# A change to a kernel

A Trainium2 kernel in raw Bass. Each change is traced through the code before it is run; then its result is given, and at the end why.

## The inputs

From the reference program:

~~~python
kernel_name = 'mk_decoder_postln_d2_seqx_r8_7a09f6'
~~~

The reference program's inputs, by name, type and shape:

~~~text
x: float32 [64, 64, 128]
ctx_1024: float32 [64, 64, 128]
mask_BxS2_bk0: bool [64, 64]
L0_attn_w_qkv: float32 [128, 384]
L0_attn_w_proj: float32 [128, 128]
L0_attn_b_proj: float32 [128]
L0_xattn_Wq: float32 [128, 128]
L0_xattn_Wk: float32 [128, 128]
L0_xattn_Wv: float32 [128, 128]
L0_xattn_Wo: float32 [128, 128]
L0_xattn_bo: float32 [128]
L0_ffn_fast_b: float32 [16, 16]
L0_ffn_w_fc: float32 [512, 128]
L0_ffn_w_proj: float32 [128, 512]
L0_ffn_u: float32 [512, 16]
L0_ffn_v: float32 [16, 128]
L0_ffn_gate: float32 []
L1_attn_Wq: float32 [128, 2048]
L1_attn_Wk: float32 [128, 2048]
L1_attn_Wv: float32 [128, 2048]
L1_attn_Wo: float32 [1024, 128]
L1_attn_lq1: float32 [64]
L1_attn_lk1: float32 [64]
L1_attn_lq2: float32 [64]
L1_attn_lk2: float32 [64]
L1_xattn_g1: float32 [128]
L1_xattn_b1: float32 [128]
L1_xattn_g2: float32 [128]
L1_xattn_b2: float32 [128]
L1_xattn_Wq: float32 [128, 1024]
L1_xattn_Wkv: float32 [128, 2048]
L1_xattn_Wout: float32 [1024, 128]
L1_ffn_router_w: float32 [128, 8]
L1_ffn_w1: float32 [8, 128, 512]
L1_ffn_b1: float32 [8, 512]
L1_ffn_w2: float32 [8, 512, 128]
L1_ffn_b2: float32 [8, 128]
~~~

## The kernel

This version passes the check below. Parts that the changes do not touch are left out, as marked.

~~~python
from contextlib import ExitStack
import concourse.bass as bass
from concourse import mybir
F32 = mybir.dt.float32
BF16 = mybir.dt.bfloat16
I32 = mybir.dt.int32
U8 = mybir.dt.uint8
U32 = mybir.dt.uint32
ALU = mybir.AluOpType
ACT = mybir.ActivationFunctionType
AX = mybir.AxisListType
P = 128
B, S, D = 64, 64, 128
NPAIR = B * S // P
NI = 2 * NPAIR
# ... lines 16 to 19 left out
FF = 512
E, CAP = 8, 512
DUMP = E * CAP
REC = D + E + 1
VW = 2 * HD0 + 2
LAMBDA = 0.8
def wait(eng, sem, count):
    if not isinstance(count, int) or count > 0:
        eng.wait_ge(sem, count)
def bcast_rows(ap, rows=P):
    return bass.AP(ap.tensor, ap.offset, [[0, rows]] + list(ap.ap))
class Core:
# ... lines 32 to 39 left out
    def keep_busy(self, bank, count):
        wide = self.identb[:, None, :].to_broadcast([P, 4, P])
# ... lines 42 to 46 left out
    def sem(self, name, ctx=None):
        ctx = ctx or self.ctx
        handle = self.nc.alloc_semaphore(name)
        if ctx not in self.sems:
            self.sems[ctx] = []
            ctx.callback(self.give_back, ctx)
        self.sems[ctx].append(handle)
        return handle
# ... lines 55 to 74 left out
class Constants:
# ... lines 76 to 87 left out
    def gpsimd(self, pool):
        core, nc = self.core, self.nc
        pool.wait_ge(self.zeroed, 3)
        nc.gpsimd.affine_select(out=core.ident[:, :], in_=core.ident[:, :], compare_op=ALU.not_equal,
                                fill=1.0, base=0, pattern=[[-1, P]], channel_multiplier=1).then_inc(self.ident_done, 1)
        for b in range(2):
            half = core.causal[b * S:(b + 1) * S, :]
            pool.wait_ge(self.ident_done, 1)
            wait(pool, self.causal_done, b)
            nc.gpsimd.affine_select(out=half, in_=half, compare_op=ALU.is_ge, fill=NEG, base=0,
                                    pattern=[[-1, S]], channel_multiplier=1).then_inc(self.causal_done, 1)
class CausalHalves:
    def __init__(self, core, ctx, tag):
        L = S // 2
# ... lines 102 to 107 left out
    def fill(self, core, nc, dve):
        L = S // 2
# ... lines 110 to 128 left out
class LowHeads:
    def __init__(self, core, ctx, consts, x_in, kv_in, x_mid, x_out, self_loads, cross_loads, later):
# ... lines 131 to 135 left out
        def sem(name):
            return core.sem(f"low_{name}", ctx)
        self.wq, self.wk, self.wo = sb("wq", [P, 2, P]), sb("wk", [P, 2, P]), sb("wo", [P, 2, P])
        self.wv = sb("wv", [P, 2, 2, P])
# ... lines 140 to 144 left out
        self.xT = sb("xT", [P, 2, 2, P])
        self.qT = sb("qT", [P, 2, P])
        self.kT = sb("kT", [P, 2, P])
        self.v_blk = sb("v_blk", [P, 2, 2, H0 // 2, VW])
        self.k_diag = sb("k_diag", [P, 2, 4, P])
        self.prob = sb("prob", [P, 2, H0, S])
        self.probT = sb("probT", [P, 8, P])
# ... lines 152 to 163 left out
        self.wv_zeroed, self.flat_done, self.w_copied, self.head_done = (sem("wv_zeroed"), sem("flat_done"),
                                                                         sem("w_copied"), sem("head_done"))
        self.xt_done, self.xT_ready = sem("xt_done"), sem("xT_ready")
        self.k_done, self.q_done, self.v_done = sem("k_done"), sem("q_done"), sem("v_done")
# ... lines 168 to 172 left out
        self.t_done, self.pT_ready, self.av_done, self.onorm_done = (sem("t_done"), sem("pT_ready"), sem("av_done"),
                                                                     sem("onorm_done"))
# ... lines 175 to 226 left out
    def tensor(self, pe, between=None):
        core, nc = self.core, self.nc
        ps_qk, ps_tail = core.bank[0], core.bank[1]
        ps_t = [core.bank[2], core.bank[3]]
        ps_v, ps_x = ps_t[0], ps_tail[:, 2 * P:4 * P]
        ps_s = [core.bank[4 + g] for g in range(4)]
        L = S // 2
        ps_o = ps_tail[:, 0:VW * H0 // 2].rearrange("p (g e) -> p g e", e=VW)
        ps_oT, ps_out = ps_t[1][:, 0:P], ps_qk[:, 2 * P:3 * P]
        def cross_weights():
            pe.wait_ge(self.loads[1].loaded, self.loads[1].all)
            pe.wait_ge(self.xT_ready, 2)
# ... lines 239 to 241 left out
            last.then_inc(self.flat_done, 1)
        def scores(i, par, cross):
# ... lines 244 to 255 left out
            if cross:
                for half in range(2):
                    for g in range(4):
                        at = slice(32 * g, 32 * (g + 1))
                        cols = slice(half * S // 2, (half + 1) * S // 2)
                        last = nc.tensor.matmul(
                            ps_s[g][:, 0:4 * S].rearrange("p (h t) -> p h t", h=4)[:, :, cols],
                            self.masks.left[at, half, :, :, :].rearrange("p b f l -> p (b f l)"),
                            self.masks.right[at, half, None, :].to_broadcast([S // 2, 4, S // 2]), start=False,
                            stop=half == 1)
                        if half and g % 2:
                            last.then_inc(self.s_done, 1)
        def turn(i, par, c):
            wait(pe, self.exp_done, 2 * i - 1 + c)
            for hp in range(4):
                src = self.prob[:, 1 - par, 8 * c + 2 * hp:8 * c + 2 * hp + 2, :].rearrange("p h t -> p (h t)")
                last = nc.tensor.transpose(ps_t[c][:, hp * P:(hp + 1) * P], src, core.ident[:, :])
# ... lines 273 to 278 stand in the diff
                if isinstance(i, int) and i == -1:
                    pe.wait_ge(self.w_copied, 5)
                wait(pe, self.xT_ready, i + 2)
                wait(pe, self.qT_ready, i + 1)
                if on(-3):
                    wait(pe, self.z_done, i - 2)
                kv = self.xT[:, 1 - par, w, :]
                nc.tensor.matmul(ps_qk[:, P:2 * P], self.wk[:, w, :], kv, start=True, stop=True).then_inc(self.k_done, 1)
            if on(-2):
                wait(pe, self.pT_ready, 2 * i - 2)
                wait(pe, self.onorm_done, i - 1)
                nc.tensor.transpose(ps_oT, self.o_norm[:, par, :], core.ident[:, :]).then_inc(self.ot_done, 1)
            if on(2):
                cross = cr(2)
                wait(pe, self.x_loaded[par], 32 * (k + 2) - 8 * NPAIR if cross else 16 * (k + 2))
                wait(pe, self.xT_ready, i + 2)
                if on(-2):
                    wait(pe, self.onorm_done, i - 1)
# ... lines 297 to 301 left out
            if on(-1):
                wait(pe, self.v_ready, i + 1 if on(0) else NI)
                turn(i, par, 0)
            if on(-2):
# ... lines 306 to 308 left out
                nc.tensor.matmul(ps_out, self.oT[:, :], self.wo[:, int(cr(-2)), :], start=True, stop=True)\
                    .then_inc(self.out_done, 1)
            if on(-1):
                if on(-2):
                    wait(pe, self.oT_ready, i - 1)
                turn(i, par, 1)
            if on(1):
# ... lines 316 to 341 stand in the diff
        core, nc = self.core, self.nc
        ps_qk, ps_t = core.bank[0], [core.bank[2], core.bank[3]]
        ps_v, ps_x, ps_oT = ps_t[0], core.bank[1][:, 2 * P:4 * P], ps_t[1][:, 0:P]
        def exps(i, par, c):
            wait(act, self.sub_done, 2 * i + 1 + c)
            half = self.prob[:, par, 8 * c:8 * c + 8, :].rearrange("p h t -> p (h t)")
            nc.scalar.activation(half, half, ACT.Exp).then_inc(self.exp_done, 1)
        def slot(i, k, par, on, cr):
# ... lines 350 to 357 left out
            if on(2):
                wait(act, self.xt_done, i + 3)
                wait(act, self.v_done, i + 1)
                n = 2 if cr(2) else 1
                nc.scalar.activation(self.xT[:, par, 0:n, :].rearrange("p m t -> p (m t)"), ps_x[:, 0:n * P], ACT.Copy)\
                    .then_inc(self.xT_ready, 1)
            if on(-1):
                wait(act, self.av_done, i - 1)
                for c in range(2):
                    wait(act, self.t_done, 2 * i - 1 + c)
                    nc.scalar.activation(self.probT[:, 4 * c:4 * c + 4, :].rearrange("p h e -> p (h e)"), ps_t[c][:, :],
                                         ACT.Copy).then_inc(self.pT_ready, 1)
# ... lines 370 to 375 left out
            if on(1):
                wait(act, self.v_done, i + 2)
                wait(act, self.av_done, i)
# ... lines 379 to 387 left out
    def vector(self, dve, between=None):
        core, nc = self.core, self.nc
        ps_tail = core.bank[1]
        ps_o = ps_tail[:, 0:VW * H0 // 2].rearrange("p (g e) -> p g e", e=VW)
        ps_out = core.bank[0][:, 2 * P:3 * P]
        def take_weights(w, src, count):
            for dst, n in ((self.wq, 0), (self.wk, 1), (self.wo, 3)):
                nc.vector.tensor_copy(dst[:, w, :], src[n]).then_inc(self.w_copied, 1)
            dve.wait_ge(self.wv_zeroed, 1)
            for odd in range(2):
                nc.vector.tensor_copy(
                    self.wv[:, w, odd, :].rearrange("p (g o e) -> p g o e", o=2, e=HD0)[:, :, odd, :],
                    src[2].rearrange("p (g o e) -> p g o e", o=2, e=HD0)[:, :, odd, :]).then_inc(self.w_copied, 1)
# ... lines 401 to 403 left out
        def highest(i, par, c):
            half, top = views(par, c)
            wait(dve, self.s_done, 2 * i + 1 + c)
            nc.vector.tensor_reduce(top, half, AX.X, ALU.max).then_inc(self.max_done, 1)
        def shift(i, par, c):
            half, top = views(par, c)
# ... lines 410 to 412 left out
            nc.vector.tensor_tensor(self.prob[:, par, 8 * c:8 * c + 8, :].rearrange("p (g h) t -> p g h t", g=2), half,
                                    top[:, :, :, None].to_broadcast([P, 2, 4, S]), ALU.subtract).then_inc(self.sub_done, 1)
        def slot(i, k, par, on, cr):
            if on(-3):
                wait(dve, self.stats_done, i - 2)
            if on(-2):
                wait(dve, self.av_done, i - 1)
# ... lines 420 to 423 left out
            if on(-2):
                wait(dve, self.ot_done, i - 3)
                wait(dve, self.inv_done, i - 1)
                nc.vector.tensor_tensor(
# ... lines 428 to 430 left out
                    .to_broadcast([P, H0 // 2, 2, HD0]), ALU.mult).then_inc(self.onorm_done, 1)
# ... lines 432 to 440 left out
            if on(-2):
# ... lines 442 to 445 left out
                nc.vector.tensor_tensor(self.z[:, par, :], self.z[:, par, :], ps_out, ALU.add).then_inc(self.z_done, 1)
# ... lines 447 to 451 left out
        nc.vector.memset(self.wv[:, :, :, :], 0.0).then_inc(self.wv_zeroed, 1)
        both = self.v_blk[:, :, :, :, :].rearrange("p n b g e -> p (n b g) e")
        nc.vector.memset(both[:, :, 2 * HD0:VW], 0.0).then_inc(self.ones_done, 1)
        dve.wait_ge(self.ones_done, 1)
        for odd in range(2):
            nc.vector.memset(both[odd * S:(odd + 1) * S, :, 2 * HD0 + odd], 1.0).then_inc(self.ones_done, 1)
        self.consts.vector_bf16(dve)
        dve.wait_ge(self.head_done, 3)
        nc.vector.tensor_reduce(self.head_of[:, :], self.all_heads[:, :].rearrange("p (g j) -> p j g", j=4), AX.X, ALU.add)\
# ... lines 461 to 471 stand in the diff
        def slot(i, k, par, on, cr):
            if on(-2):
                if isinstance(i, int) and i == 2:
                    for loads in self.loads:
                        pool.wait_ge(loads.later_loaded, 16)
                wait(pool, self.res_loaded[par], 16 * k)
                wait(pool, self.y_done, i - 3)
                nc.gpsimd.tensor_tensor(self.z[:, par, :], self.x_res[:, par, :], self.bias_rows[int(cr(-2))][:, :], ALU.add)\
                    .then_inc(self.zb_done, 1)
            if on(1):
                wait(pool, self.s_done, 2 * i)
                wait(pool, self.kT_ready, i + 2)
                nc.gpsimd.tensor_tensor(self.k_diag[:, 1 - par, :, :],
                                        self.kT[:, 1 - par, None, :].to_broadcast([P, 4, P]),
                                        self.head_of[:, :, None].to_broadcast([P, 4, P]), ALU.mult)\
                    .then_inc(self.kd_ready, 1)
            if on(-3):
                wait(pool, self.veps_done, i - 2)
                nc.gpsimd.tensor_tensor(self.rstd[:, 1 - par, :], self.rstd[:, 1 - par, :], core.eps_pow[:, :], ALU.pow)\
                    .then_inc(self.rstd_done, 1)
            if on(-3):
                wait(pool, self.stored[1 - par], 16 * (k - 2 + par))
                wait(pool, self.rstd_done, i - 2)
                nc.gpsimd.tensor_tensor(self.y[:, 1 - par, :], self.z[:, 1 - par, :],
                                        self.mean_var[:, 1 - par, 0:1].to_broadcast([P, P]), ALU.subtract)\
                    .then_inc(self.yc_done, 1)
                wait(pool, self.yc_done, i - 2)
                nc.gpsimd.tensor_tensor(self.y[:, 1 - par, :], self.y[:, 1 - par, :],
                                        self.rstd[:, 1 - par, :].to_broadcast([P, P]), ALU.mult).then_inc(self.y_done, 1)
        self.consts.gpsimd(pool)
        pool.wait_ge(self.head_done, 1)
        pool.wait_ge(self.consts.causal_done, 2)
        nc.gpsimd.affine_select(out=self.all_heads[:, :], in_=self.all_heads[:, :], compare_op=ALU.is_ge, fill=0.0,
                                base=0, pattern=[[-HD0, H0]], channel_multiplier=1).then_inc(self.head_done, 1)
        pool.wait_ge(self.head_done, 2)
        nc.gpsimd.affine_select(out=self.all_heads[:, :], in_=self.all_heads[:, :], compare_op=ALU.is_ge, fill=0.0,
                                base=HD0 - 1, pattern=[[HD0, H0]], channel_multiplier=-1).then_inc(self.head_done, 1)
        pool.wait_ge(self.head_done, 4)
        self.slots(pool, slot, between)
def feed_forward_loads(core, ctx, w_fc, w_proj, u, v, fast_b, gate):
    NT, R = FF // P, u.shape[1]
# ... lines 513 to 519 left out
class FeedForwardWeights:
    def __init__(self, core, ctx, kept, loads):
        self.core, self.nc = core, core.nc
        self.ternary, self.low_rank = loads
        NT = FF // P
# ... lines 525 to 527 left out
        def sem(name):
            return core.sem(f"ffnw_{name}", ctx)
        self.w_hidden, self.w_out = sb("w_hidden", [P, FF]), core.sb("ffnw_w_out", [P, NT, P], F32, kept)
        self.sc, self.thr, self.nthr = sb("sc", [P, 2 * NT]), sb("thr", [P, 2 * NT]), sb("nthr", [P, 2 * NT])
        self.above, self.below = sb("above", [P, 2 * NT, P]), sb("below", [P, 2 * NT, P])
# ... lines 533 to 572 stand in the diff
            dve.wait_ge(self.low_rank.loaded, self.low_rank.all)
            nc.vector.scalar_tensor_tensor(out=self.w_hidden[:, :], in0=self.bank_lr[:, :],
# ... lines 575 to 580 stand in the diff
        def transposes(half):
            for t in range(NT):
                last = nc.tensor.transpose(self.bank_w[half][:, t * P:(t + 1) * P], self.ternary.tile["w"][:, half * NT + t, :],
                                           core.ident[:, :])
            last.then_inc(self.wt_done, 1)
        if i == NI:
            pe.wait_ge(low.sub_done, 2 * NI)
            pe.wait_ge(self.low_rank.loaded, self.low_rank.all)
            for t in range(NT):
# ... lines 590 to 596 stand in the diff
            nc.tensor.matmul(self.bank_m[0:R, 0:D], self.fbT[:, :], self.low_rank.tile["v"][:, :], start=True, stop=True)\
                .then_inc(self.m_done, 1)
            transposes(1)
        if i == NI + 2:
            pe.wait_ge(self.copied, 4)
            nc.tensor.matmul(self.bank_lr[:, :], self.m_sb[:, :], self.uT[:, :], start=True, stop=True).then_inc(self.lr_done, 1)
    def scalar(self, act, i, low):
        nc, R = self.nc, self.R
        NT = FF // P
        if i == NI:
# ... lines 607 to 610 left out
            nc.scalar.activation(self.above[:, 0:NT, :].rearrange("p t d -> p (t d)"), self.bank_w[0][:, :], ACT.Copy)\
# ... lines 612 to 618 left out
class FeedForward:
    GP = 2
    NG = NPAIR // 2
    def __init__(self, core, kept, x_in, x_out, weights, low):
        self.core, self.nc, self.x_in, self.x_out, self.weights, self.low = core, core.nc, x_in, x_out, weights, low
        GP, NT = self.GP, FF // P
        def sb(name, shape, dt=F32):
            return core.sb(f"ffn_{name}", shape, dt, kept)
        def sem(name):
            return core.sem(f"ffn_{name}")
        self.x = sb("x", [P, 4, GP, P])
        self.xT = sb("xT", [P, 2, GP * P])
# ... lines 631 to 641 left out
        self.xt_done, self.xT_ready, self.h_done, self.relu_done, self.sq_done, self.out_done = (
            sem("xt_done"), sem("xT_ready"), sem("h_done"), sem("relu_done"), sem("sq_done"), sem("out_done"))
# ... lines 644 to 661 left out
    def load(self, sp, g, m):
        GP = self.GP
        wait(sp, self.z_done, g - 3)
        for par in range(2):
            wait(sp, self.low.stored[par], 16 * (g + 1) + 8 * NPAIR)
# ... lines 667 to 684 left out
    def tensor(self, pe, between=None):
        core, nc, GP, NT = self.core, self.nc, self.GP, FF // P
        x, xT, r2, ps_x, ps_h, ps_out = self.x, self.xT, self.r2, self.ps_x, self.ps_h, self.ps_out
        w_hidden, w_out = self.weights.w_hidden, self.weights.w_out
        def slot(g, k, m, on):
            if on(1):
                wait(pe, self.x_loaded[(m + 1) % 4], 16 * (k + 1 + (m + 1) // 4))
                wait(pe, self.xT_ready, g + 1)
# ... lines 693 to 695 left out
            if on(0):
                wait(pe, self.xT_ready, g + 1)
                if isinstance(g, int) and g == 0:
                    pe.wait_ge(self.weights.ready, 1)
                    pe.wait_ge(self.low.pT_ready, 2 * NI)
# ... lines 701 to 712 left out
        pe.wait_ge(self.low.z_done, NI)
        self.slots(pe, slot, between)
        self.drain(pe, slot)
    def scalar(self, act, between=None, drain=False):
        nc, GP, NT = self.nc, self.GP, FF // P
        def slot(g, k, m, on):
            if on(1):
                wait(act, self.xt_done, g + 2)
                wait(act, self.h_done, NT * g)
                nc.scalar.activation(self.xT[:, (m + 1) % 2, :], self.ps_x[:, 0:GP * P], ACT.Copy).then_inc(self.xT_ready, 1)
# ... lines 723 to 733 left out
        nc, GP, NT = self.nc, self.GP, FF // P
# ... lines 735 to 771 left out
    def gpsimd(self, pool, between=None, drain=False):
        core, nc = self.core, self.nc
        def slot(g, k, m, on):
            if on(-1):
                wait(pool, self.veps_done, g)
                nc.gpsimd.tensor_tensor(self.rstd[:, (m + 1) % 2, :], self.rstd[:, (m + 1) % 2, :],
                                        core.eps_pow[:, :].to_broadcast([P, self.GP]), ALU.pow).then_inc(self.rstd_done, 1)
        if drain:
            self.drain(pool, slot)
        else:
            self.slots(pool, slot, between)
def first_layer(core, kept, x_in, kv_in, x_mid, x_out, x_end, loads, early, diff_inputs, lam):
    nc = core.nc
    with ExitStack() as ctx:
# ... lines 786 to 790 left out
        low = LowHeads(core, ctx, consts, x_in, kv_in, x_mid, x_out, self_loads, cross_loads, later)
        weights = FeedForwardWeights(core, ctx, kept, ffn_loads)
# ... lines 793 to 795 left out
        def _(sp):
            low.sync(sp, lambda i: ffn.sync_first(sp, i))
            ffn.sync(sp, lambda g: diff_inputs.sync(sp, g, ffn))
            for par in range(2):
                sp.wait_ge(low.stored[par], 16 * NPAIR)
        @block.tensor
        def _(pe):
            low.tensor(pe, lambda i: weights.tensor(pe, i, low))
            ffn.tensor(pe, lambda g: second.tensor(pe, g, low, weights))
            core.keep_busy(core.bank[5], 5)
        @block.scalar
        def _(act):
            low.scalar(act, lambda i: (weights.scalar(act, i, low), second.scalar_low(act, i)))
            ffn.scalar(act, lambda g: second.scalar(act, g))
        @block.vector
        def _(dve):
            low.vector(dve, lambda i: (weights.vector(dve, i, low), second.vector_low(dve, i)))
# ... lines 813 to 819 stand in the diff
    def __init__(self, core, ctx, tag, pairs_of_heads, w_q, w_k, w_v, w_o):
        self.raw = core.sb(f"{tag}_raw_qkv", [P, 3, pairs_of_heads, P], F32, ctx)
        self.wo = core.sb(f"{tag}_raw_o", [P, H1 // 2, D], F32, ctx)
        self.loaded = [core.sem(f"{tag}_w_loaded{n}") for n in range(3)]
# ... lines 824 to 848 left out
class DiffWeights:
    def __init__(self, core, ctx, early, inputs, lam):
        self.core, self.nc, self.early, self.inputs, self.lam = core, core.nc, early, inputs, lam
        def sb(name, shape):
            return core.sb(f"diffw_{name}", shape, F32, ctx)
        def sem(name):
            return core.sem(f"diffw_{name}", ctx)
# ... lines 856 to 870 left out
    def tensor(self, pe, g, low, ffn_weights):
        nc, flat, raw = self.nc, self.flat, self.early.raw
        for m in self.transposed.get(g, ()):
            n, q = m % 2, m // 2
            if m == 0:
                pe.wait_ge(low.z_done, NI)
# ... lines 877 to 911 left out
    def vector_low(self, dve, i):
        nc, lam_done, scale = self.nc, self.lam_done, self.vo_scale
        if i == NI - 4:
# ... lines 915 to 918 left out
            nc.vector.tensor_reduce(self.lam_dot[:, :], self.lam_prod[:, :, :], AX.X, ALU.add).then_inc(self.lam_dot_done, 1)
        if i == NI - 2:
# ... lines 921 to 924 left out
            nc.vector.tensor_scalar(scale[:, :], scale[:, :], LAMBDA, -1.0, ALU.add, ALU.mult).then_inc(lam_done, 1)
# ... lines 926 to 932 left out
    def gpsimd(self, pool, g):
        if g == 0:
            half = H1 // 2
            pool.wait_ge(self.lam_done, 3)
            pool.wait_ge(self.early.loaded[2], self.early.all)
            self.nc.gpsimd.tensor_tensor(self.inputs.wv2[:, :, :].rearrange("p t d -> p (t d)"),
                                         self.early.raw[:, 2, half:H1, :].rearrange("p t d -> p (t d)"),
                                         self.vo_scale[:, :].to_broadcast([P, half * P]), ALU.mult).then_inc(self.wv2_done, 1)
class LatentInputs:
# ... lines 942 to 948 left out
        def sem(name):
            return core.sem(f"lat_{name}")
# ... lines 951 to 1013 left out
    def gpsimd(self, pool, i):
        nc, r_const = self.nc, self.r_const
        if i == 0:
            pool.wait_ge(r_const, 4)
            nc.gpsimd.iota(self.order_i[:, :], pattern=[[-1, E]], base=E, channel_multiplier=0).then_inc(r_const, 1)
            pool.wait_ge(r_const, 5)
            nc.gpsimd.iota(self.dump_i[:, :], pattern=[[P, 1]], base=DUMP, channel_multiplier=1).then_inc(r_const, 1)
            pool.wait_ge(r_const, 6)
            nc.gpsimd.iota(self.token_i[:, :], pattern=[[P, 1]], base=B * S, channel_multiplier=-1).then_inc(r_const, 1)
            pool.wait_ge(r_const, 7)
            nc.gpsimd.affine_select(out=self.tri[:, :], in_=self.tri[:, :], compare_op=ALU.is_ge, fill=0.0, base=0,
                                    pattern=[[1, P]], channel_multiplier=-1).then_inc(r_const, 1)
# ... lines 1026 to 1040 left out
    def products(self, pe):
# ... lines 1042 to 1044 left out
        for u, (kind, q) in enumerate(self.prods):
            if u == 3:
                pe.wait_ge(self.score_copied, 2)
            for t in range(4):
                for par in range(2):
                    rows, hp = slice(par * HD1, (par + 1) * HD1), 4 * q + t
# ... lines 1051 to 1072 left out
        for u, par in ((2, 1), (3, 0), (3, 1)):
# ... lines 1074 to 1076 left out
def differential_attention_phase(core, ctx, x_in, x_out, cat_out, ctx_in, early, inputs, ffn, latent):
    nc = core.nc
    NH = 2 * H1
    HS = 8
    L = S // 2
    LO, WIDE = HS * L, 3 * HS * L
    with ExitStack() as own:
        def sb(name, shape, dt=F32):
            return core.sb(f"diff_{name}", shape, dt, ctx)
        def sem(name):
            return core.sem(f"diff_{name}", own)
        w_score, wv2 = inputs.w_score, inputs.wv2
        wv = [early.raw[:, 2, 0:H1 // 2, :], wv2[:, :, :]]
# ... lines 1090 to 1094 left out
        x_rep = sb("x_rep", [P, 2, D])
        xT = sb("xT", [P, P])
        keys = sb("keys", [P, 2, HS, P])
        prob, probT = sb("prob", [P, 2, WIDE]), sb("probT", [P, 2, WIDE])
# ... lines 1099 to 1105 left out
        ps_mix = core.bank[4:8]
# ... lines 1107 to 1111 left out
        xt_done, xT_ready = sem("xt_done"), sem("xT_ready")
# ... lines 1113 to 1144 left out
        def _(sp):
# ... lines 1146 to 1149 left out
            def load_rep(i):
                for b in range(2):
                    src = x_in[bass.ds(i, 1), b * S:(b + 1) * S, :].rearrange("o (th p) d -> p (o th) d", p=L)
                    for qi in range(2):
                        at = (2 * b + qi) * L
                        sp.dma_start(x_rep[at:at + L, :, :], src).then_inc(rep_loaded, 16)
# ... lines 1156 to 1182 left out
        def _(pe):
# ... lines 1184 to 1189 left out
            def key_bank(n, d, k, ready, count):
                wait(pe, ready, count)
                for j in range(4):
                    for at in strips:
                        last = nc.tensor.matmul(ring[(k + d) % 2][at, j * P:(j + 1) * P],
                                                w_score[:, H1 * (k // 2) + HS * d + 4 * (k % 2) + j, at], xT[:, :],
                                                start=True, stop=True)
                last.then_inc(k_done, 1)
            def mixes(n, d):
                pe.wait_ge(pT_done, n + 1)
                wait(pe, mix_act, 2 * n)
                wait(pe, mix_dve, 2 * n)
# ... lines 1202 to 1212 stand in the diff
                pe.wait_ge(mix_dve, 2 * (n + 1))
                for t in range(4):
                    for att in range(2):
                        for at in strips:
                            par = at.start // HD1
                            tokens = mix[:, att:4 - att:3 - 2 * att, 2 * t + par, :, :].rearrange("p f b l -> p b f l")
                            last = nc.tensor.matmul(
                                ps_mix[0][at, t * P:(t + 1) * P].rearrange("p (b f l) -> p b f l", b=2, f=2),
                                wv[att][:, 4 * d + t, at], tokens, start=(att == 0), stop=(att == 1))
# ... lines 1222 to 1244 left out
            def pair(i):
                for d in range(2):
                    n = 2 * i + d
                    if have(i):
                        if d == 0:
                            pe.wait_ge(xT_ready, i + 1)
# ... lines 1251 to 1285 left out
            pe.wait_ge(ffn.xT_ready, ffn.NG)
# ... lines 1287 to 1292 left out
        def _(act):
            def copy_xT(i):
                act.wait_ge(xt_done, i + 1)
                wait(act, s_done, 4 * i)
                nc.scalar.activation(xT[:, :], ring[0][:, 0:P], ACT.Copy).then_inc(xT_ready, 1)
# ... lines 1298 to 1303 left out
            def exps(n, d, part):
                act.wait_ge(sub_done, 2 * n + part + 1)
                cols = prob[:, d, LO:WIDE] if part == 0 else prob[:, d, 0:LO]
                nc.scalar.activation(cols, cols, ACT.Exp).then_inc(exp_done, 1)
            def pair(i):
                for d in range(2):
                    n = 2 * i + d
                    done = have(i, 1) if d == 0 else have(i)
# ... lines 1312 to 1346 left out
        def _(dve):
# ... lines 1348 to 1381 left out
            def pair(i):
                for d in range(2):
                    n = 2 * i + d
                    done = have(i, 1) if d == 0 else have(i)
# ... lines 1386 to 1452 left out
        def _(pool):
            def power(m, count):
                pool.wait_ge(veps_done[m], count)
                nc.gpsimd.tensor_tensor(rstd[:, m:m + 1], rstd[:, m:m + 1], core.eps_pow[:, :], ALU.pow)\
                    .then_inc(rstd_done[m], 1)
# ... lines 1458 to 1492 left out
def latent_attention_and_experts(core, x_in, out_rows, cat, a, latent, route, xe):
    nc = core.nc
    NCH = 4 * NPAIR
    T = 2 * S
    L = S // 2
    with ExitStack() as ctx:
        def sb(name, shape, dt=F32):
            return core.sb(f"lat_{name}", shape, dt, ctx)
        def sem(name):
            return core.sem(f"lat_{name}")
# ... lines 1503 to 1508 left out
        probT = sb("probT", [P, 2, 4, 4, T])
# ... lines 1510 to 1515 left out
        ps_o = ps_c[0][:, 0:D]
# ... lines 1517 to 1595 left out
        def _(pe):
# ... lines 1597 to 1619 left out
            def outputs(i, first, end):
                for n in range(first, end):
                    odd, m = n // 8, n % 8
# ... lines 1623 to 1626 left out
            def scores(n, i, c, par):
# ... lines 1628 to 1630 left out
                for m in range(4):
                    b, hp = m // 2, m % 2
# ... lines 1633 to 1850 left out
        def _(pool):
            def scatter(i, par):
                final = isinstance(i, int) and i == NPAIR + 2
                pool.wait_ge(rows_ready, i - 2)
                if not final:
                    pool.wait_ge(dest_done, i - 2)
                    nc.gpsimd.tensor_tensor(dump[:, :], dump[:, :], dump_step[:, :], ALU.add).then_inc(dump_done, 1)
                if isinstance(i, int):
                    wait(pool, token_done, 2 * (i - 3))
                nc.gpsimd.tensor_copy(y_s[:, 1 - par, D + E:REC], token[:, :]).then_inc(token_done, 1)
                pool.wait_ge(token_done, 2 * (i - 3) + 1)
                if final:
                    pool.wait_ge(dest_done, i - 2)
                else:
                    nc.gpsimd.tensor_tensor(token[:, :], token[:, :], dump_step[:, :], ALU.subtract).then_inc(token_done, 1)
                pool.indirect_dma_start(out=xe, out_offset=bass.IndirectOffsetOnAxis(ap=dest[:, 1 - par:2 - par], axis=0),
                                        in_=y_s[:, 1 - par, :], in_offset=None).then_inc(scattered[1 - par], 16)
# ... lines 1868 to 1890 left out
class Routing:
    def __init__(self, core, ctx):
        NT = FF // P
# ... lines 1894 to 1907 left out
class Experts:
    NT, NR = FF // P, CAP // P
    def __init__(self, core, ctx, out_rows, xe, a, route, rows_scattered, norms_stored):
        self.core, self.nc, self.out_rows, self.xe, self.a, self.route = core, core.nc, out_rows, xe, a, route
        self.rows_scattered, self.norms_stored = rows_scattered, norms_stored
        NT, NR = self.NT, self.NR
        def sb(name, shape, dt=F32):
            return core.sb(f"exp_{name}", shape, dt, ctx)
        def sem(name):
            return core.sem(f"exp_{name}")
# ... lines 1918 to 1934 left out
    def sync(self, sp):
        nc, route, NT, NR = self.nc, self.route, self.NT, self.NR
        def load_rows(e):
            wait(sp, self.z_done, NR * (e - 3))
# ... lines 1939 to 1944 left out
        for e in range(2, E):
            sp.wait_ge(self.h_done, NT * (e - 1))
            route.load_w1(sp, self.a, e)
            sp.wait_ge(self.z_done, NR * (e - 1))
# ... lines 1949 to 1951 left out
    def tensor(self, pe):
        nc, route, NT, NR = self.nc, self.route, self.NT, self.NR
# ... lines 1954 to 1966 left out
        def outputs(e):
            pe.wait_ge(self.relu_done, NT * (e + 1))
            pe.wait_ge(route.w2_loaded[e % 2], 16 * (e // 2 + 1))
            for r in range(NR):
                wait(pe, self.z_done, NR * e + r - 2)
# ... lines 1972 to 1983 left out
    def scalar(self, act):
        nc, route, NT, NR = self.nc, self.route, self.NT, self.NR
# ... lines 1986 to 1992 left out
        for e in range(E):
            if e + 1 < E:
                take_rows(e + 1)
            wait(act, self.out_done, NR * (e - 1))
# ... lines 1997 to 2000 left out
    def vector(self, dve):
        nc, route, NT, NR = self.nc, self.route, self.NT, self.NR
        def prepare(e):
            dve.wait_ge(self.expo_done, e + 1)
            nc.vector.tensor_reduce(self.total[:, e, :], self.expo[:, e, :, :], AX.X, ALU.add).then_inc(self.total_done, 1)
# ... lines 2006 to 2015 left out
        def statistics(e, r):
            dve.wait_ge(self.z_done, NR * e + r + 1)
            nc.vector.bn_stats(self.stats[:, e % 2, r, :], self.z[:, e % 2, r, :]).then_inc(self.stats_done, 1)
        def variances(e, half):
            for r in (2 * half, 2 * half + 1):
                dve.wait_ge(self.stats_done, NR * e + r + 1)
                nc.vector.bn_aggr(self.mean_var[:, e % 2, r, :], self.stats[:, e % 2, r, :]).then_inc(self.mv_done, 1)
            dve.wait_ge(self.mv_done, NR * e + 2 * half + 2)
            nc.vector.tensor_scalar(self.rstd[:, e % 2, 2 * half:2 * half + 2], self.mean_var[:, e % 2, 2 * half:2 * half + 2, 1],
                                    EPS, None, ALU.add).then_inc(self.veps_done, 1)
        def norms(e, half):
            dve.wait_ge(self.rstd_done, 2 * e + half + 1)
            for r in (2 * half, 2 * half + 1):
                nc.vector.tensor_scalar(self.y[:, e % 2, r, :], self.z[:, e % 2, r, :], self.mean_var[:, e % 2, r, 0:1],
                                        self.rstd[:, e % 2, r:r + 1], ALU.subtract, ALU.mult).then_inc(self.y_done, 1)
        def finish(e):
            dve.wait_ge(self.base_done, NR * (e + 1))
            for r in range(NR):
                dve.wait_ge(self.out_done, NR * e + r + 1)
                nc.vector.scalar_tensor_tensor(out=self.z[:, e % 2, r, :], in0=self.ps_out[(NR * e + r) % 3][:, 0:D],
                                               scalar=self.gate[:, e, r:r + 1], in1=self.base[:, e % 2, r, :],
                                               op0=ALU.mult, op1=ALU.add).then_inc(self.z_done, 1)
                if r > 0:
                    statistics(e, r - 1)
# ... lines 2040 to 2051 stand in the diff
                prepare(e)
            if e > 0:
                finish(e - 1)
    def gpsimd(self, pool):
        nc, route, NT, NR = self.nc, self.route, self.NT, self.NR
        def power(e, half):
            pool.wait_ge(self.veps_done, 2 * e + half + 1)
            cols = self.rstd[:, e % 2, 2 * half:2 * half + 2]
            nc.gpsimd.tensor_tensor(cols, cols, self.core.eps_pow[:, :].to_broadcast([P, 2]), ALU.pow)\
                .then_inc(self.rstd_done, 1)
        def scatter(e, r):
            pool.wait_ge(self.y_done, NR * e + r + 1)
            pool.indirect_dma_start(out=self.out_rows, out_offset=bass.IndirectOffsetOnAxis(ap=self.place[:, e, r:r + 1], axis=0),
                                    in_=self.y[:, e % 2, r, :], in_offset=None, bounds_check=B * S - 1,
# ... lines 2066 to 2077 stand in the diff
def decoder(nc, a, out):
    stage = [nc.dram_tensor(f"stage{n}", (NPAIR, P, D), F32, kind="Internal").ap() for n in range(4)]
    cat = nc.dram_tensor("cat", (B, 2 * S, D), F32, kind="Internal").ap()
    pairs = lambda t: t.rearrange("(n b) s d -> n (b s) d", b=2)
# ... lines 2082 to 2131 left out
~~~

## The check

Each version is built for the chip and then run in the instruction-level simulator with its race detector on. The run must end, and the outputs must be finite and agree with the reference within bounds. A version can fail by a data race, a semaphore race, a deadlock, NaN or inf, wrong values, a read of memory that it has not written, or a refusal by the build. The simulator fills memory that was never written with NaN and refuses most reads of bytes that still belong to an earlier tile.

## Change 1, to the kernel above

~~~diff
--- before.py
+++ after.py
@@ -273,6 +273,26 @@
             last.then_inc(self.t_done, 1)
         def slot(i, k, par, on, cr):
             if on(0):
+                wait(pe, self.pT_ready, 2 * i - 3)
+                for b in range(2):
+                    for n in range(4):
+                        odd, at = n // 2, b * S + L * (n % 2)
+                        last = nc.tensor.matmul(ps_v[L * n:L * (n + 1), b * P:(b + 1) * P],
+                                                self.xT[:, par, int(cr(0)), at:at + L], self.wv[:, int(cr(0)), odd, :],
+                                                start=True, stop=True)
+                last.then_inc(self.v_done, 1)
+            if on(-2):
+                wait(pe, self.onorm_done, i - 2)
+                wait(pe, self.xT_ready, i + 2 if on(1) else NI)
+                for hp in range(8):
+                    if hp % 4 == 0:
+                        wait(pe, self.pT_ready, 2 * i - 3 + hp // 4)
+                    for n in range(4):
+                        at = slice(L * n, L * (n + 1))
+                        last = nc.tensor.matmul(ps_o[at, hp, :], self.probT[:, hp, at], self.v_blk[:, par, n // 2, hp, :],
+                                                start=True, stop=True)
+                last.then_inc(self.av_done, 1)
+            if on(0):
                 scores(i, par, cr(0))
             if on(1):
                 w = int(cr(1))
@@ -316,26 +336,8 @@
                 wait(pe, self.kT_ready, i + 2)
                 nc.tensor.matmul(ps_qk[:, 0:P], self.wq[:, w, :], self.xT[:, 1 - par, 0, :], start=True, stop=True)\
                     .then_inc(self.q_done, 1)
-                wait(pe, self.pT_ready, 2 * i - 1)
-                for b in range(2):
-                    for n in range(4):
-                        odd, at = n // 2, b * S + L * (n % 2)
-                        last = nc.tensor.matmul(ps_v[L * n:L * (n + 1), b * P:(b + 1) * P], kv[:, at:at + L],
-                                                self.wv[:, w, odd, :], start=True, stop=True)
-                last.then_inc(self.v_done, 1)
             if isinstance(i, int) and i == -1:
                 cross_weights()
-            if on(-1):
-                wait(pe, self.onorm_done, i - 1)
-                wait(pe, self.xT_ready, i + 3 if on(2) else NI)
-                for hp in range(8):
-                    if hp % 4 == 0:
-                        wait(pe, self.pT_ready, 2 * i - 1 + hp // 4)
-                    for n in range(4):
-                        at = slice(L * n, L * (n + 1))
-                        last = nc.tensor.matmul(ps_o[at, hp, :], self.probT[:, hp, at], self.v_blk[:, 1 - par, n // 2, hp, :],
-                                                start=True, stop=True)
-                last.then_inc(self.av_done, 1)
         pe.wait_ge(self.consts.ident_done, 1)
         self.slots(pe, slot, between)
     def scalar(self, act, between=None):
@@ -461,11 +463,11 @@
             .then_inc(self.head_done, 1)
         dve.wait_ge(self.loads[0].loaded, self.loads[0].all)
         take_weights(0, [self.loads[0].tile["raw"][:, n, :] for n in range(4)], 0)
-        dve.wait_ge(self.flat_done, 1)
-        take_weights(1, [ps_tail[:, n * P:(n + 1) * P] for n in range(4)], 5)
         dve.wait_ge(self.consts.causal_done, 2)
         dve.wait_ge(self.consts.bf16_done, 1)
         self.masks.fill(core, nc, dve)
+        dve.wait_ge(self.flat_done, 1)
+        take_weights(1, [ps_tail[:, n * P:(n + 1) * P] for n in range(4)], 5)
         self.slots(dve, slot, between)
     def gpsimd(self, pool, between=None):
         core, nc = self.core, self.nc
@@ -533,40 +535,28 @@
         self.proj_sum = sb("proj_sum", [P, 1])
         self.uT, self.fbT, self.m_sb = sb("uT", [R, FF]), sb("fbT", [R, R]), sb("m", [R, D])
         self.q, self.ut_done, self.m_done, self.lr_done = sem("quant"), sem("ut_done"), sem("m_done"), sem("lr_done")
+        self.ternary_step = sem("ternary_step")
         self.wt_done, self.copied, self.ready = sem("wt_done"), sem("copied"), sem("ready")
         self.bank_uT, self.bank_m, self.bank_lr = core.bank[4], core.bank[5], core.bank[6]
         self.bank_w = [core.bank[7], core.bank[4]]
         self.R = R
     def vector(self, dve, i, low):
         nc, w = self.nc, self.ternary.tile["w"]
-        sc, thr, nthr, above, below = self.sc, self.thr, self.nthr, self.above, self.below
+        sc, thr, nthr, above = self.sc, self.thr, self.nthr, self.above
         NT = FF // P
-        wide = [P, 2 * NT, P]
         def step(at, ins):
             ins.then_inc(self.q, 1)
             dve.wait_ge(self.q, at)
-        if i == NPAIR - 4:
+        if i == 3:
             dve.wait_ge(self.ternary.loaded, self.ternary.all)
             step(1, nc.vector.tensor_reduce(sc[:, :], w[:, :, :], AX.X, ALU.add, apply_absolute_value=True))
-        if i == NPAIR - 3:
+        if i == 4:
             step(2, nc.vector.tensor_reduce(self.proj_sum[:, :], sc[:, NT:2 * NT], AX.X, ALU.add))
             step(3, nc.vector.tensor_scalar(sc[:, 0:NT], sc[:, 0:NT], 1.0 / D, 1e-5, ALU.mult, ALU.max))
             step(4, nc.vector.tensor_scalar(sc[:, NT:2 * NT], self.proj_sum[:, :].to_broadcast([P, NT]), 1.0 / FF, 1e-5,
                                             ALU.mult, ALU.max))
             step(5, nc.vector.tensor_scalar(thr[:, :], sc[:, :], 0.5, None, ALU.mult))
             step(6, nc.vector.tensor_scalar(nthr[:, :], sc[:, :], -0.5, None, ALU.mult))
-        if i == NPAIR - 2:
-            step(7, nc.vector.tensor_tensor(above[:, :, :], w[:, :, :], thr[:, :, None].to_broadcast(wide), ALU.is_gt))
-        if i == NPAIR - 1:
-            step(8, nc.vector.tensor_tensor(below[:, :, :], w[:, :, :], nthr[:, :, None].to_broadcast(wide), ALU.is_lt))
-        if i == NPAIR:
-            step(9, nc.vector.tensor_tensor(above[:, :, :], above[:, :, :], below[:, :, :], ALU.subtract))
-        if i == NPAIR + 1:
-            step(10, nc.vector.tensor_tensor(below[:, :, :], above[:, :, :], w[:, :, :], ALU.subtract))
-        if i == NPAIR + 2:
-            step(11, nc.vector.tensor_tensor(above[:, :, :], w[:, :, :], below[:, :, :], ALU.add))
-        if i == NPAIR + 3:
-            step(12, nc.vector.tensor_tensor(w[:, :, :], above[:, :, :], sc[:, :, None].to_broadcast(wide), ALU.mult))
         if i == NI + 2:
             dve.wait_ge(self.copied, 5)
             dve.wait_ge(self.lr_done, 1)
@@ -575,6 +565,35 @@
                                            scalar=self.low_rank.tile["gate"][:, :],
                                            in1=above[:, 0:NT, :].rearrange("p t d -> p (t d)"), op0=ALU.mult,
                                            op1=ALU.add).then_inc(self.ready, 1)
+    def gpsimd(self, pool, i):
+        nc, NT = self.nc, FF // P
+        half_of = [P, NT, P]
+        def step(at, half):
+            cols = slice(half * NT, (half + 1) * NT)
+            w, above, below = self.ternary.tile["w"][:, cols, :], self.above[:, cols, :], self.below[:, cols, :]
+            thr, nthr, sc = (t[:, cols, None].to_broadcast(half_of) for t in (self.thr, self.nthr, self.sc))
+            pool.wait_ge(self.q, 6)
+            wait(pool, self.ternary_step, 2 * at + half)
+            if at == 0:
+                done = nc.gpsimd.tensor_tensor(above, w, thr, ALU.is_gt)
+            elif at == 1:
+                done = nc.gpsimd.tensor_tensor(below, w, nthr, ALU.is_lt)
+            elif at == 2:
+                done = nc.gpsimd.tensor_tensor(above, above, below, ALU.subtract)
+            elif at == 3:
+                done = nc.gpsimd.tensor_tensor(below, above, w, ALU.subtract)
+            elif at == 4:
+                done = nc.gpsimd.tensor_tensor(above, w, below, ALU.add)
+            else:
+                done = nc.gpsimd.tensor_tensor(w, above, sc, ALU.mult)
+            done.then_inc(self.ternary_step, 1)
+        if 5 <= i < 8:
+            step((i - 5) // 2, (i - 5) % 2)
+        if NPAIR - 4 <= i < NPAIR + 4:
+            at = i - NPAIR + 7
+            step(at // 2, at % 2)
+        if i == NPAIR + 3:
+            step(5, 1)
     def tensor(self, pe, i, low):
         core, nc, R = self.core, self.nc, self.R
         NT = FF // P
@@ -590,7 +609,7 @@
                 nc.tensor.transpose(self.bank_uT[0:R, t * P:(t + 1) * P], self.low_rank.tile["u"][:, t, :], core.ident[:, :])
             nc.tensor.transpose(self.bank_m[0:R, 0:R], self.low_rank.tile["fb"][:, :], core.ident[0:R, 0:R])\
                 .then_inc(self.ut_done, 1)
-            pe.wait_ge(self.q, 12)
+            pe.wait_ge(self.ternary_step, 12)
             transposes(0)
         if i == NI + 1:
             pe.wait_ge(self.copied, 2)
@@ -813,7 +832,7 @@
             ffn.vector(dve, lambda g: second.vector(dve, g))
         @block.gpsimd
         def _(pool):
-            low.gpsimd(pool)
+            low.gpsimd(pool, lambda i: weights.gpsimd(pool, i))
             ffn.gpsimd(pool, lambda g: second.gpsimd(pool, g))
     return ffn
 class EarlyWeights:
@@ -1202,11 +1221,14 @@
                 wait(pe, o_copied, n)
                 for q in range(4):
                     at = slice(L * q, L * (q + 1))
-                    nc.tensor.matmul(ps_mix[q][:, :], x_rep[at, 0, :], probT[at, d, 0:2 * LO], start=True, stop=False)
+                    for half in (slice(0, D // 2), slice(D // 2, D)):
+                        nc.tensor.matmul(ps_mix[q][half, :], x_rep[at, 0, half], probT[at, d, 0:2 * LO], start=True,
+                                         stop=False)
                 for q in range(4):
                     at = slice(L * q, L * (q + 1))
-                    last = nc.tensor.matmul(ps_mix[q][:, LO:2 * LO], x_rep[at, 1, :], probT[at, d, 2 * LO:WIDE],
-                                            start=False, stop=True)
+                    for half in (slice(0, D // 2), slice(D // 2, D)):
+                        last = nc.tensor.matmul(ps_mix[q][half, LO:2 * LO], x_rep[at, 1, half], probT[at, d, 2 * LO:WIDE],
+                                                start=False, stop=True)
                 last.then_inc(mix_done, 1)
             def values(n, d):
                 pe.wait_ge(mix_act, 2 * (n + 1))
@@ -2040,12 +2062,9 @@
                 if r == 2:
                     variances(e, 0)
             wait(dve, self.scattered[e % 2], 16 * NR * (e // 2))
-            if e == E - 1:
-                norms(e, 0)
             statistics(e, NR - 1)
             variances(e, 1)
-            if e < E - 1:
-                norms(e, 0)
+            norms(e, 0)
             norms(e, 1)
         for e in range(E + 1):
             if e < E:
@@ -2066,12 +2085,14 @@
                                     oob_is_err=False).then_inc(self.scattered[e % 2], 16)
         pool.wait_ge(self.norms_stored, 16 * NPAIR)
         for e in range(E):
-            power(e, 0)
+            if e < E - 1:
+                power(e, 0)
+                power(e, 1)
             pool.wait_ge(self.place_done, e + 1)
-            if e == E - 1:
-                scatter(e, 0)
-            power(e, 1)
-            for r in range(1 if e == E - 1 else 0, NR):
+            for r in range(NR):
+                if e == E - 2 and r == 2:
+                    power(e + 1, 0)
+                    power(e + 1, 1)
                 scatter(e, r)
         for p in range(2):
             pool.wait_ge(self.scattered[p], 16 * NR * (E // 2))
~~~

### Trace

1. The hunks in order.
   - `LowHeads.tensor`: the value products (`ps_v`, bank 2, `v_done`) and attention products (`ps_o`, bank 1, `av_done`) move from the end of a slot to the start of the next.
   - `LowHeads.vector`: `masks.fill` moves before `take_weights(1)`, which reads bank 1.
   - `FeedForwardWeights`: new semaphore `ternary_step`. Reductions run at slots 3 and 4. The six wide operations leave Vector and become 12 half operations on Pool. The PE waits `ternary_step` 12 instead of `q` 12.
   - `first_layer` passes a `between` to Pool.
   - `mixes`: each K=32, M=128 matmul becomes two with M=64.
   - `Experts`: norms and powers are reordered for the last experts.

2. Indices of the moved products. Old slot j computed v for item j+1 with `xT[:, 1 - par]`, `w = int(cr(1))` and a wait for `pT_ready` 2j-1. With i = j+1, the new code uses `par`, `cr(0)` and 2i-3, which is the same item, buffer and count. Old av for item j-1 waited `onorm_done` j-1, `xT_ready` j+3 if `on(2)`, and `pT_ready` 2j-1 and 2j. The new waits are i-2, i+2 if `on(1)`, and 2i-3 and 2i-2. They are equal. `v_blk[:, par]` at i has the parity of item i-2.
   - First trip, i=0: v(0) runs, the `pT_ready` count of -3 is skipped, and `v_done` becomes 1.
   - i=2: av(0) needs `pT_ready` 1 and then 2, `onorm_done` 0, and `xT_ready` 4.
   - Last, with NI = 64: v(63) in slot 63 and av(63) in slot 65, where `on(1)` is false and the wait is `xT_ready` 64. An `on(-3)` stage exists, so slot 65 is run.

3. On the PE queue only two neighbours change: `cross_weights()` now precedes v(0), and `between(i)` precedes v(i+1) and av(i-1). Can `cross_weights` starve? It needs `xT_ready` 2. Scalar slot -1 supplies that in its `on(2)` block, with `v_done` count 0 skipped. Its wait for `v_done` 1 stands later, in `on(1)`. PE then reaches v(0) in slot 0. No cycle is visible.

4. Scalar/PE cycle in a middle slot. Scalar slot i `on(1)` waits `v_done` i+2 and `av_done` i, now produced at the start of PE slot i+1. That start needs `pT_ready` 2i-1 and 2i and `xT_ready` i+3. All three are issued earlier in Scalar slot i. `onorm_done` i-1 comes from Vector slot i, which needs `av_done` i-1 from the start of PE slot i. The chain goes forward only.

5. Bank 1. `ps_o` takes 144 columns (VW=18) and `ps_x` takes columns 256 to 511. av(i-2) waits for `xT_ready` i+2, so Scalar has finished reading `ps_x`. The next transposes in slot i wait `onorm_done` i-1, so Vector has finished `ps_o`. In bank 2, v(i) follows the `pT_ready` wait and `turn` waits `v_ready` i+1. The guards stand as before.

6. The tail. PE `between(64)` now precedes av(63). It waits `sub_done` 128, the low-rank loads and `ternary_step` 12. None of the printed producers depends on av(63), since Pool finishes the steps at slot 35. `between(65)` waits for `copied` 2, from Scalar after its slot 64, which needs `av_done` 63, issued at the start of PE slot 64. That closes.

7. Masks before cross weights. Could the slot 0 transposes overwrite bank 1 while Vector still copies cross weights? Formerly a mask completion also implied `w_copied` 10; now it does not. The guard for that write lies in lines 297 to 301 or the rest of `scores`, which are left out. The printed code uses an explicit `w_copied` 5 wait for the self weights. `masks.fill` ahead of `flat_done` removes a dependency. Nothing printed shows a lost guard.

8. Ternary steps on Pool. Slots 5, 6, 7 give (0,0), (0,1), (1,0). Slots 28 to 35 give index 3 to 10, that is (1,1) to (5,0); slot 35 adds (5,1). The waits are 0 (skipped), 1, 2, ..., 11, and the final value is 12. Each step waits for its predecessor, which also satisfies the rule in the Trainium skill's GPSIMD page that consecutive Pool instructions do not order the cores.

9. Data of those steps. `pool.wait_ge(self.q, 6)` orders `sc`, `thr`, `nthr` and the Vector read of `w`. Per half, the operands are [P, 4, P] fp32 in SBUF, so no PSUM operand arises. The arithmetic is (w>thr)-(w<nthr), minus w, plus w, times scale, as before. PE transposes read `w` after 12. Scalar rewrites `above` only after the transposes it copies, and Vector reads it after `copied` 5. No Vector write of `above` remains.

10. Do slots 3 to 7 reach the callback as integers? `isinstance(i, int)` shows that some slots are dynamic, and `slots` is left out. A `between` that skipped them would leave `q` at 0 and hang the PE. Slots 28 to 35 were served before. The two groups, with a double step at 35, fit a dynamic loop over 8 to 27. When the ternary load is issued is likewise not printed, and slot 3 now waits for it. This is a remaining risk, without a printed failure.

11. `mixes`. LO = 256, so the first output is 512 fp32, one bank. Row tile q writes only bank 4+q, on partitions 0-63 and then 64-127. By the Trainium skill's PSUM page, `start=True` clears the bank in the quadrants written, so the second half's clear leaves quadrants 0 and 1 alone. The later `start=False` matmuls add on columns 256 to 511 where bits are set. Row tiles stay in separate banks. Output starts 0 and 64 match column tiles. `mix_done` sits on the last matmul, and the TensorE page states in-order completion.

12. `Experts` for e below 7: Vector order is unchanged. Pool issues both powers before the place wait. For e=6, scatters 0 and 1 go out, then Pool waits `veps_done` 15 and 16, from `finish(7)`. Does that need scatter(6,2)? It waits `scattered[1]` at 16*4*3 = 192, from experts 1, 3 and 5, all issued. Scatter(6) counts on `scattered[0]`. `norms(7,0)` then meets `rstd_done` 15, `norms(7,1)` meets 16, and scatters 2 and 3 of expert 6 follow with y slot 0 untouched. Expert 7 skips the powers, so each is issued once. No deadlock.

13. Weighing. Every printed count agrees. The riskiest new access is Pool's rewriting of the ternary weights, closed by `q` 6, the `ternary_step` chain and the PE wait for 12. The residue is the unseen slot loop, load timing and the bank 1 guard. If one failed, the first symptom would be a hang or a race, but the forecast is a pass.

Verdict before the run: it passes the check (chance of passing: 80 in 100).

### Result

The version was refused by the build.

~~~text
AssertionError: tensor_tensor on nc.gpsimd: is_gt with in0 dt.float32, in1 dt.float32 and out dt.float32 has no Pool-engine datapath: with a floating-point out the Pool engine runs only pow, or add, subtract and mult on floating-point inputs (neuron-cc: NCC_IBIR766 "the Pool engine only supports pow/add/subtract/mult for float TensorTensor", or NCC_IXCG966 / NCC_IXCG083 when in0 is a 32- or 64-bit integer); use nc.vector.tensor_tensor
  line 183, in written: between(i)
  line 835, in <lambda>: low.gpsimd(pool, lambda i: weights.gpsimd(pool, i))
  line 591, in gpsimd: step((i - 5) // 2, (i - 5) % 2)
  line 578, in step: done = nc.gpsimd.tensor_tensor(above, w, thr, ALU.is_gt)
~~~

## Trying a fix

The message refuses `is_gt` in a Pool `tensor_tensor` with float32 operands and output: Pool runs only pow, or add, subtract and mult there. Its lines 591 and 578 are the Pool callback's first step, `step((i - 5) // 2, (i - 5) % 2)` at slot 5, and the `at == 0` branch. Change 1 moved that comparison from Vector. The `at == 1` branch, with `is_lt`, has the same fault and would be refused next. The other four operations are subtract, subtract, add and mult, which Pool has. A repair can return both comparisons to Vector, keep the remaining arithmetic on Pool, and renumber. Vector raises `q` to 7 and 8 in slots 5 and 6; Pool waits for 8 and does eight half steps in slots 28 to 35; the PE waits `ternary_step` 8.

~~~diff
--- before.py
+++ after.py
@@ -558,4 +558,10 @@
             step(5, nc.vector.tensor_scalar(thr[:, :], sc[:, :], 0.5, None, ALU.mult))
             step(6, nc.vector.tensor_scalar(nthr[:, :], sc[:, :], -0.5, None, ALU.mult))
+        if i == 5:
+            step(7, nc.vector.tensor_tensor(above[:, :, :], w[:, :, :], thr[:, :, None].to_broadcast([P, 2 * NT, P]),
+                                            ALU.is_gt))
+        if i == 6:
+            step(8, nc.vector.tensor_tensor(self.below[:, :, :], w[:, :, :],
+                                            nthr[:, :, None].to_broadcast([P, 2 * NT, P]), ALU.is_lt))
         if i == NI + 2:
             dve.wait_ge(self.copied, 5)
@@ -572,27 +578,19 @@
             cols = slice(half * NT, (half + 1) * NT)
             w, above, below = self.ternary.tile["w"][:, cols, :], self.above[:, cols, :], self.below[:, cols, :]
-            thr, nthr, sc = (t[:, cols, None].to_broadcast(half_of) for t in (self.thr, self.nthr, self.sc))
-            pool.wait_ge(self.q, 6)
+            sc = self.sc[:, cols, None].to_broadcast(half_of)
+            pool.wait_ge(self.q, 8)
             wait(pool, self.ternary_step, 2 * at + half)
             if at == 0:
-                done = nc.gpsimd.tensor_tensor(above, w, thr, ALU.is_gt)
+                done = nc.gpsimd.tensor_tensor(above, above, below, ALU.subtract)
             elif at == 1:
-                done = nc.gpsimd.tensor_tensor(below, w, nthr, ALU.is_lt)
+                done = nc.gpsimd.tensor_tensor(below, above, w, ALU.subtract)
             elif at == 2:
-                done = nc.gpsimd.tensor_tensor(above, above, below, ALU.subtract)
-            elif at == 3:
-                done = nc.gpsimd.tensor_tensor(below, above, w, ALU.subtract)
-            elif at == 4:
                 done = nc.gpsimd.tensor_tensor(above, w, below, ALU.add)
             else:
                 done = nc.gpsimd.tensor_tensor(w, above, sc, ALU.mult)
             done.then_inc(self.ternary_step, 1)
-        if 5 <= i < 8:
-            step((i - 5) // 2, (i - 5) % 2)
         if NPAIR - 4 <= i < NPAIR + 4:
-            at = i - NPAIR + 7
+            at = i - NPAIR + 4
             step(at // 2, at % 2)
-        if i == NPAIR + 3:
-            step(5, 1)
     def tensor(self, pe, i, low):
         core, nc, R = self.core, self.nc, self.R
@@ -610,5 +608,5 @@
             nc.tensor.transpose(self.bank_m[0:R, 0:R], self.low_rank.tile["fb"][:, :], core.ident[0:R, 0:R])\
                 .then_inc(self.ut_done, 1)
-            pe.wait_ge(self.ternary_step, 12)
+            pe.wait_ge(self.ternary_step, 8)
             transposes(0)
         if i == NI + 1:
~~~

Pool keeps only subtract, add and mult, so the refusal should go. `q` 8 orders both comparison results and Vector's reads of `w` before Pool; the Pool waits run 0 to 7 and end at 8, which the PE awaits. Slots 5 and 28 to 35 were already meant for callbacks, but Vector's slot loop is not printed. The larger risk is a fault elsewhere in the change that the refusal hid, above all the bank 1 guard or the split `mixes`. Chance of passing: 77 in 100.

The patched version passed the check.

The run confirms that the build accepts the remaining Pool operations and that the Vector slots 5 and 6, the `q` 8 wait and the `ternary_step` counts work in the check; the patched version was not run on a chip. The patch cures the fault. It gives up two of the six stages meant for Pool and the early Pool slots 5 to 7. The moved products, split `mixes` and `Experts` order passed together, none tested alone.

## Why change 1 failed

The deciding rule comes from the builder: with a floating-point out, the Pool engine has no comparison in `tensor_tensor`, whatever the tiles' memory or the semaphores around them. Before the change both comparisons stood on `nc.vector`, outside that rule, and Pool ran none of the six stages.

On a chip. The build refuses this version, so no program exists and nothing reaches a chip.

The trace in hindsight. Step 9 went wrong by what it left out, and the forecast of a pass in step 13 rests on that gap. It wrote "Per half, the operands are [P, 4, P] fp32 in SBUF, so no PSUM operand arises" and of the operations said only that the arithmetic was "as before". Dtype and memory were tested, the ALU operation was not; that Pool runs every operation Vector runs was assumed. The printed code gave the hint: in the kernel before the change, every printed `nc.gpsimd.tensor_tensor` uses `ALU.add`, `ALU.mult`, `ALU.subtract` or `ALU.pow`, and the printed comparisons on Pool appear only as `compare_op` of `affine_select`, another instruction. The hint alone is not the rule, but it marked `ALU.is_gt` and `ALU.is_lt` as new among the printed Pool `tensor_tensor` calls.

Step 10 left open whether `between` receives integer slots such as 5. The traceback shows that the Pool callback does reach `step` there. The residual risks in step 13 (slot loop, load timing, bank 1 guard) are not what failed. The counts in steps 2, 8 and 12 recount correctly, and the patched version keeps the moved products, the split `mixes` and the `Experts` order.

To carry over. When elementwise work moves from Vector to Pool, check the ALU operation of each call as well as its dtype and memory: the builder accepts a Pool `tensor_tensor` with a floating-point out only for pow, or for add, subtract and mult, these three depending on the input dtypes, so `is_gt` and `is_lt` on fp32 are refused.
